# A change to a kernel

A Trainium2 kernel in raw Bass. Each change is traced through the code before it is run; then its result is given, and at the end why.

## The inputs

From the reference program:

~~~python
kernel_name = 'mk_xattn_seq_d2_seqx_r4_2d4f19'
~~~

The reference program's inputs, by name, type and shape:

~~~text
x: float32 [16, 100, 512]
ctx_2048: float32 [16, 361, 512]
mask_Bx1xSxS2_ff0: float32 [16, 1, 100, 361]
mask_BxS2_bf1: bool [16, 361]
L0_xattn_Wq: float32 [512, 512]
L0_xattn_bq: float32 [512]
L0_xattn_Wk: float32 [512, 128]
L0_xattn_bk: float32 [128]
L0_xattn_Wv: float32 [512, 128]
L0_xattn_bv: float32 [128]
L0_xattn_Wo: float32 [512, 512]
L0_xattn_bo: float32 [512]
L0_xattn_gamma: float32 [512]
L0_xattn_beta: float32 [512]
L1_xattn_Wq: float32 [512, 512]
L1_xattn_Wk: float32 [512, 512]
L1_xattn_Wv: float32 [512, 512]
L1_xattn_Wo: float32 [512, 512]
L1_xattn_ln_gamma: float32 [512]
L1_xattn_ln_beta: float32 [512]
L1_xattn_gate: float32 [1]
~~~

## The kernel

This version passes the check below. Parts that the changes do not touch are left out, as marked.

~~~python
from contextlib import ExitStack
import concourse.bass as bass
from concourse import mybir
F32 = mybir.dt.float32
F32R = mybir.dt.float32r
U8 = mybir.dt.uint8
ALU = mybir.AluOpType
ACT = mybir.ActivationFunctionType
P = 128
BIG = 3.0e38
def wait_from(engine, semaphore, count):
    if not isinstance(count, int) or count > 0:
        engine.wait_ge(semaphore, count)
def two_layer_cross_attention(nc, x_rows, x_cols, ctx_rows, ctx_cols, mask0, mask1,
                              wq0, wk0, wv0, wo0, wq1, wk1, wv1, wo1, columns, rows, identity, repeat, out):
    NB, T, D = x_rows.shape
    S = ctx_rows.shape[1]
    C = D // P
    KVH, HD0 = 8, 16
    GR = D // (KVH * HD0)
    HD1 = 32
    SC = 3
    SP = -(-S // SC)
    SE = S + (S & 1)
    SW = 364
    NH = 48
# ... lines 27 to 31 left out
    NPR = 6
# ... lines 33 to 35 left out
    with ExitStack() as ctx:
        def sb(name, shape, dt=F32):
            return ctx.enter_context(nc.sbuf_tensor(name, shape, dt))
        def sem(name):
            return ctx.enter_context(nc.semaphore(name))
        WQ0 = sb("WQ0", [P, C, D])
        WO0 = sb("WO0", [P, C, D])
        WQ1 = sb("WQ1", [P, C, D])
        WO1 = sb("WO1", [P, C, D])
        WK0h, WK0l = sb("WK0h", [P, C, P], F32R), sb("WK0l", [P, C, P], F32R)
        WV0h, WV0l = sb("WV0h", [P, C, P], F32R), sb("WV0l", [P, C, P], F32R)
        WK1h, WK1l = sb("WK1h", [P, C, D], F32R), sb("WK1l", [P, C, D], F32R)
        WV1h, WV1l = sb("WV1h", [P, C, D], F32R), sb("WV1l", [P, C, D], F32R)
        COLS = sb("COLS", [P, GR + 1 + 2 * C])
        BQ0, BK0, G1, B1 = (COLS[:, 0:GR], COLS[:, GR:GR + 1], COLS[:, GR + 1:GR + 1 + C],
                            COLS[:, GR + 1 + C:GR + 1 + 2 * C])
        ROWS = sb("ROWS", [P, P + 3 * D + 1])
        BV0, BO0, G0, B0 = (ROWS[:, 0:P], ROWS[:, P:P + D], ROWS[:, P + D:P + 2 * D], ROWS[:, P + 2 * D:P + 3 * D])
        GT = ROWS[:, P + 3 * D:P + 3 * D + 1]
        ident = sb("ident", [P, P])
        mhalf = sb("mhalf", [P, SC])
        AT = sb("AT", [P, C, SW])
        TH, TL = sb("TH", [P, C, SW], F32R), sb("TL", [P, C, SW], F32R)
# ... lines 59 to 65 stand in the diff
        KHL = sb("KHL", [P, 2, SW], F32R)
        V0T = sb("V0T", [P, SC * SP])
        K0S = sb("K0S", [P, 4, SW], F32R)
        V0P = sb("V0P", [P, SC, KVH, 3 * HD0])
        XT = sb("XT", [P, C, T])
        QHL = sb("QHL", [P, 2, GR, T], F32R)
        Q1S = sb("Q1S", [P, NJ, C, T], F32R)
        RP = sb("RP", [P, 2, P], F32R)
        Q0S = sb("Q0S", [P, 4, GR, T], F32R)
        MK0, MU, MK1 = sb("MK0", [P, S]), sb("MU", [P, S], U8), sb("MK1", [P, S])
        PR = sb("PR", [P, NPR, SW])
        MN, SM = sb("MN", [P, NH]), sb("SM", [P, NH])
# ... lines 78 to 83 left out
        SX = sb("SX", [P, C, P])
        RI = SX[:, :, :].rearrange("p a b -> p (a b)")
        OT = sb("OT", [P, C, T])
# ... lines 87 to 93 stand in the diff
        k1_scr = nc.dram_tensor("k1_scr", (2, 2, P, 2, SW), F32, kind="Internal").ap()
        q_scr = nc.dram_tensor("q_scr", (2, P, GR * T), F32, kind="Internal").ap()
        SCO = ctx.enter_context(nc.psum_tensor("SCO", [P, 3, 512], F32))
        TP = ctx.enter_context(nc.psum_tensor("TP", [P, 2, 512], F32))
        OA = ctx.enter_context(nc.psum_tensor("OA", [P, 512], F32))
        PJ = ctx.enter_context(nc.psum_tensor("PJ", [P, 2, 512], F32))
# ... lines 100 to 102 left out
        l_ct, l_nat, l_xt, l_xn = sem("l_ct"), sem("l_nat"), sem("l_xt"), sem("l_xn")
        l_mk0, l_mk1 = sem("l_mk0"), sem("l_mk1")
        kst, kld, qld = ([sem(f"{n}{par}") for par in range(2)] for n in ("kst", "kld", "qld"))
        k1st, k1ld = ([sem(f"{n}{half}") for half in range(2)] for n in ("k1st", "k1ld"))
        qst, ost, l_id = sem("qst"), sem("ost"), sem("l_id")
        rep_id, rep_mm, rep_act, rep_dve = sem("rep_id"), sem("rep_mm"), sem("rep_act"), sem("rep_dve")
        k0w_h, v0w_h, k1w_h, v1w_h = sem("k0w_h"), sem("v0w_h"), sem("k1w_h"), sem("v1w_h")
        k0w_l, v0w_l, k1w_l, v1w_l, w_q0 = sem("k0w_l"), sem("v0w_l"), sem("k1w_l"), sem("v1w_l"), sem("w_q0")
# ... lines 111 to 119 stand in the diff
        q0_mm, q0_h, q0_l = sem("q0_mm"), sem("q0_h"), sem("q0_l")
        v0_mm, v0_t, v0_tr, v0_ev = sem("v0_mm"), sem("v0_t"), sem("v0_tr"), sem("v0_ev")
        c_st, c_mv, c_ve, c_rs = sem("c_st"), sem("c_mv"), sem("c_ve"), sem("c_rs")
        k1_mm, k1_h, k1_l = sem("k1_mm"), sem("k1_h"), sem("k1_l")
        v1_mm, v1_ev = sem("v1_mm"), sem("v1_ev")
        mk1_a, mk1_b = sem("mk1_a"), sem("mk1_b")
        scored, shifted, prob = sem("scored"), sem("shifted"), sem("prob")
        pt_mm, pt_act, pt_dve = sem("pt_mm"), sem("pt_act"), sem("pt_dve")
        rcp, sums_x = sem("rcp"), sem("sums_x")
        pv, sums_t, inv, attn = sem("pv"), sem("sums_t"), sem("inv"), sem("attn")
        xb, out0_mm, res, y_st, y_mv, y_ve, y_rs = (sem("xb"), sem("out0_mm"), sem("res"), sem("y_st"),
                                                    sem("y_mv"), sem("y_ve"), sem("y_rs"))
        y_n, y_ok, yt_mm, yt_ev = sem("y_n"), sem("y_ok"), sem("yt_mm"), sem("yt_ev")
        q1_mm, q1_h, q1_l, out1_mm, fin = sem("q1_mm"), sem("q1_h"), sem("q1_l"), sem("out1_mm"), sem("fin")
        met_dve, met_pool, met_sp = sem("met_dve"), sem("met_pool"), sem("met_sp")
        def spans(counts):
            ends = {}
            at = 0
            for k in sorted(counts):
# ... lines 139 to 158 stand in the diff
                return pt_dve, DVE_OUTS * b + (p + 3) // 4
# ... lines 160 to 166 left out
        def _(sp):
# ... lines 168 to 198 left out
            def store_keys1(b, m):
                sp.wait_ge(k1_h, 4 * b + m + 1)
                sp.wait_ge(k1_l, 4 * b + m + 1)
                dst = k1_scr[:, m // 2, :, m % 2, :].rearrange("h p s -> p h s")
                sp.dma_start(dst, K1HL[:, m % 2, :, :].bitcast(F32)).then_inc(k1st[m // 2], 16)
            def load_keys1(b, half):
                sp.wait_ge(k1st[half], 32 * b + 32)
                for term in range(4):
                    src = k1_scr[term % 2, half].rearrange("(j d) m f -> d j (m f)", d=HD1)
                    dst = K1S[32 * term:32 * term + 32, :, 2 * half:2 * half + 2, :].bitcast(F32)
                    sp.dma_start(dst.rearrange("d j m s -> d j (m s)"), src).then_inc(k1ld[half], 16)
# ... lines 210 to 233 left out
            sp.wait_ge(wk_c, C)
# ... lines 235 to 241 stand in the diff
                sp.wait_ge(ct_l2, 2 * b + 2)
# ... lines 243 to 245 left out
                sp.dma_start(MU[0:T, :], mask1[b + 1].partition_broadcast(T)).then_inc(l_mk1, 16)
# ... lines 247 to 279 stand in the diff
        @block.tensor
        def _(pe):
            def mm3(dst, wh, wl, xh, xl, start, stop):
                pe.matmul(dst, wh, xh, start=start, stop=False)
                pe.matmul(dst, wl, xh, start=False, stop=False)
                return pe.matmul(dst, wh, xl, start=False, stop=stop)
            def mm3_step(term, dst, wh, wl, xh, xl, start, stop):
                w, x = ((wh, xh), (wl, xh), (wh, xl))[term]
                return pe.matmul(dst, w, x, start=start and term == 0, stop=stop and term == 2)
# ... lines 289 to 313 stand in the diff
                last.then_inc(v0_tr, 1)
# ... lines 315 to 359 left out
            def sums_transposed(b, u):
                dst = OA[:, 2 * T:4 * T] if u < 2 else PJ[:, 1, :]
                pe.wait_ge(sums_x, 3 * b + u + 1)
                for m in range(2 if u < 2 else C):
                    last = pe.transpose(dst[:, m * T:(m + 1) * T], SX[0:T, m, :], ident[0:T, 0:T])
# ... lines 365 to 371 stand in the diff
                    half, c = divmod(i, C)
                    cols = slice(half * (D // 2), (half + 1) * (D // 2))
                    last = pe.matmul(PJ[0:T, 1, cols], OT[:, c, :], WO1[:, c, cols], start=c == 0, stop=c == C - 1)
# ... lines 375 to 379 left out
            def keys1(q, i):
                m, c, term = i // (3 * C), i // 3 % C, i % 3
                cols = slice(m * P, (m + 1) * P)
                last = mm3_step(term, PJ[:, K1_BANK[m], 0:SW], WK1h[:, c, cols], WK1l[:, c, cols], TH[:, c, :],
# ... lines 384 to 399 stand in the diff
            pe.wait_ge(ct_h, 2)
            pe.wait_ge(ct_l2, 2)
            keys0(range(6))
            pe.wait_ge(ct_l, 1)
# ... lines 404 to 417 left out
            last.then_inc(kb_mm, 1)
            pe.wait_ge(wk_g, C)
            for c in range(C):
# ... lines 421 to 452 stand in the diff
                        for G in range(2):
                            pe.wait_ge(kld[G], 32 * b + 32)
                            pe.wait_ge(qld[G], 64 * b + 64)
                        pe.wait_ge(v0_ev, b + 1)
                    for k in (2 * p, 2 * p + 1):
                        if k >= 3 or not first:
                            pe.wait_ge(prob, NH * b + k - 2)
                        score(b, k)
                    if p in PV1_TAIL and not first:
# ... lines 462 to 474 stand in the diff
                        out1(b - 1, range(*OUT1_STEPS[p]))
                    if p >= 2:
                        transpose_probs(b, p - 2)
# ... lines 478 to 518 stand in the diff
                    r = slice(32 * j, 32 * j + 32)
                    for hl in range(2):
                        last = pe.matmul(REP_BANK[j], RP[r, hl, :], QHL[r, hl, :, :].rearrange("p m t -> p (m t)"),
# ... lines 522 to 537 stand in the diff
                        if k >= 35:
# ... lines 539 to 568 stand in the diff
            batch(0, True, True)
            with pe.Fori(1, NB - 1) as b:
# ... lines 571 to 580 left out
        def _(dve):
            def split_ctx(q, c):
                dve.wait_ge(l_ct, 16 * q + 16)
                dve.tensor_copy(TH[:, c, :], AT[:, c, :]).then_inc(ct_h, 1)
                dve.wait_ge(ct_h, 2 * q + c + 1)
                dve.tensor_tensor(TL[:, c, :], AT[:, c, :], TH[:, c, :].bitcast(F32), ALU.subtract).then_inc(ct_l2, 1)
            def split_ctx_high(q):
# ... lines 588 to 600 stand in the diff
                dve.wait_ge(v0_tr, q + 1)
                dve.tensor_tensor(V0P[0:SP, :, :, HD0:2 * HD0],
                                  bank[0:SP, 0:SC * P].rearrange("p (s h d) -> p s h d", s=SC, h=KVH),
                                  BV0[0:SP, :].rearrange("p (h d) -> p h d", h=KVH).unsqueeze(1)
                                  .to_broadcast([SP, SC, KVH, HD0]), ALU.add)\
                    .then_inc(v0_ev, 1)
            def ctx_stats(q, s):
                if s == 0:
                    dve.wait_ge(l_nat, 32 * q + 32)
                dve.bn_stats(CST[0:SP, s, :], NAT[0:SP, s, :]).then_inc(c_st, 1)
            def ctx_mean(q):
                dve.wait_ge(c_st, 3 * q + 3)
                wait_from(dve, c_ve, q)
                dve.sem_inc(met_dve, 1)
                for s in range(SC):
# ... lines 616 to 623 stand in the diff
            def shift(b, k):
                dve.wait_ge(scored, NH * b + k + 1)
# ... lines 626 to 654 left out
            def unit_outputs(b, u):
# ... lines 656 to 659 left out
                dve.tensor_tensor(dst.rearrange("p c t -> p (c t)"), OA[:, 0:n], RI[:, 0:n], ALU.mult)\
                    .then_inc(attn, 1)
# ... lines 662 to 667 stand in the diff
            dve.memset(V1[:, SC - 1, :], 0.0).then_inc(nat_zero, 1)
            dve.memset(RSB[:, :], 1.0).then_inc(pad_zero, 1)
            dve.memset(ONES[:, :], 1.0).then_inc(pad_zero, 1)
# ... lines 671 to 676 left out
            for c in range(2):
                split_ctx(0, c)
            dve.wait_ge(v0w_h, 1)
# ... lines 680 to 686 stand in the diff
            dve.wait_ge(k0_mm, 1)
            keys0_low(0)
            queries0_low(0)
            dve.wait_ge(kb_mm, 1)
# ... lines 691 to 698 left out
            dve.wait_ge(pool_zero, 3)
# ... lines 700 to 712 stand in the diff
                    if p % 4 == 0 and (p > 0 or not first):
                        if p > 0:
# ... lines 715 to 722 stand in the diff
                        repeat_sums(b - 1, 2)
                    if p == 5 and not first:
# ... lines 725 to 745 stand in the diff
                dve.sem_inc(met_dve, 1)
# ... lines 747 to 751 left out
                dve.wait_ge(y_rs, b + 1)
# ... lines 753 to 763 stand in the diff
                    dve.wait_ge(rep_mm, 4 * b + j + 1)
                    dve.tensor_copy(Q1S[:, j, :, :].rearrange("p m t -> p (m t)"), REP_BANK[j]).then_inc(rep_dve, 1)
                dve.wait_ge(mk1_b, b + 1)
# ... lines 767 to 783 stand in the diff
            batch(NB - 1, False, False)
            probs_out(NB - 1, NPAIR - 3)
            repeat_sums(NB - 1, 2)
            unit_outputs(NB - 1, 2)
            result(NB - 1)
        @block.scalar
# ... lines 790 to 805 stand in the diff
                wait_from(act, pt_mm, NPAIR * b + k // 2 - 2)
                act.activation(PR[0:T, k % NPR, 0:S], SCO[0:T, k % 3, 0:S], ACT.Exp, bias=MN[0:T, k:k + 1],
                               scale=-1.0, accum_out=SM[0:T, k:k + 1]).then_inc(prob, 1)
# ... lines 809 to 822 left out
            def values1(b, s, bank):
                act.wait_ge(v1_mm, 3 * b + s + 1)
                act.activation(V1[0:SP, s, :], bank, ACT.Copy, scale=CRS[0:SP, s:s + 1]).then_inc(v1_ev, 1)
            def keys1_high(b, m, first):
                act.wait_ge(k1_b, 4 * b + m + 1)
                if m >= 2:
                    act.wait_ge(k1st[0], 32 * b + 32)
                elif not first:
                    act.wait_ge(k1st[1], 32 * b)
                act.activation(K1HL[:, m % 2, 0, :], K1F[:, :], ACT.Copy).then_inc(k1_h, 1)
# ... lines 833 to 852 left out
            act.activation(GT, GT, ACT.Tanh).then_inc(gate_t, 1)
            values0_copied(0, SCO[:, 2, :])
            act.wait_ge(l_v1, 16)
# ... lines 856 to 871 stand in the diff
# ... lines 872 to 880 left out
                    if p == 5 and not first:
# ... lines 882 to 922 stand in the diff
            batch(NB - 1, False, False)
            exps(NB - 1, NH - 2)
# ... lines 925 to 929 left out
        def _(pool):
            def split_ctx_low(q):
                pool.wait_ge(ct_h2, q + 1)
                pool.tensor_tensor(TL[:, 2:4, :], AT[:, 2:4, :], TH[:, 2:4, :].bitcast(F32), ALU.subtract)\
                    .then_inc(ct_l, 1)
            def ctx_rstd(q):
                pool.wait_ge(c_mv, 3 * q + 3)
                pool.sem_inc(met_pool, 1)
                pool.tensor_scalar(CVE[0:SP, :], CMV[0:SP, :, 1], EPS1, None, ALU.add).then_inc(c_ve, 1)
                pool.wait_ge(c_ve, q + 1)
# ... lines 940 to 946 stand in the diff
            def keys1_low(b, m):
                pool.wait_ge(k1_f, 4 * b + m + 1)
                pool.tensor_tensor(K1F[:, :], K1F[:, :], KB[:, m:m + 1].to_broadcast([P, SW]), ALU.add)\
                    .then_inc(k1_b, 1)
# ... lines 951 to 959 stand in the diff
            pool.memset(PR[:, :, :], 0.0).then_inc(pool_zero, 1)
# ... lines 961 to 975 stand in the diff
                pool.tensor_scalar(MK1[0:T, :], MU[0:T, :], -1.0, BIG, ALU.add, ALU.mult).then_inc(mk1_a, 1)
# ... lines 977 to 1000 stand in the diff
            batch(NB - 1, False)
def kernel(**inputs):
# ... lines 1003 to 1006 left out
    D, C, KVH, HD, GR = 512, 4, 8, 16, 4
# ... lines 1008 to 1043 left out
~~~

## The check

Each version is built for the chip and then run in the instruction-level simulator with its race detector on. The run must end, and the outputs must be finite and agree with the reference within bounds. A version can fail by a data race, a semaphore race, a deadlock, NaN or inf, wrong values, a read of memory that it has not written, or a refusal by the build. The simulator fills memory that was never written with NaN and refuses most reads of bytes that still belong to an earlier tile.

## Change 1, to the kernel above

~~~diff
--- before.py
+++ after.py
@@ -59,7 +59,8 @@
         CST, CMV, CVE, CRS = sb("CST", [P, SC, 6]), sb("CMV", [P, SC, 2]), sb("CVE", [P, SC]), sb("CRS", [P, SC])
         K1HL = sb("K1HL", [P, 2, 2, SW], F32R)
         K1F = sb("K1F", [P, SW])
-        RSB, KB, VB, ONES = sb("RSB", [P, SW]), sb("KB", [P, C]), sb("VB", [P, D]), sb("ONES", [P, P])
+        RSB, KB, VBC, GB, ONES = (sb("RSB", [P, SW]), sb("KB", [P, C]), sb("VBC", [P, C]), sb("GB", [P, D]),
+                                  sb("ONES", [P, P]))
         K1S = sb("K1S", [P, NJ, C, SW], F32R)
         V1 = sb("V1", [P, SC, D])
         NAT = V1
@@ -87,7 +88,6 @@
         R0, Y = sb("R0", [P, D]), sb("Y", [P, D])
         YST, YMV, YVE, YRS = sb("YST", [P, 6]), sb("YMV", [P, 2]), sb("YVE", [P, 1]), sb("YRS", [P, 1])
         YT = OT
-        BREP = Y[:, :].rearrange("p (c n) -> p c n", c=C)
         WK1_raw = PT_flat[:, 0:C * D].rearrange("p (c n) -> p c n", c=C)
         WV1_raw = PT_flat[:, WV1_AT:WV1_AT + C * D].rearrange("p (c n) -> p c n", c=C)
         k_scr = nc.dram_tensor("k_scr", (2, 2, P // 2, SW), F32, kind="Internal").ap()
@@ -111,9 +111,10 @@
         gate_t, w_q0b, pad_zero, nat_zero = sem("gate_t"), sem("w_q0b"), sem("pad_zero"), sem("nat_zero")
         wk_g, wk_cm, wk_c, wv_g, wv_cm, wv_c = (sem("wk_g"), sem("wk_cm"), sem("wk_c"), sem("wv_g"), sem("wv_cm"),
                                                 sem("wv_c"))
-        kb_mm, kb_ev, brep, vb_mm, vb_ev = sem("kb_mm"), sem("kb_ev"), sem("brep"), sem("vb_mm"), sem("vb_ev")
-        dg, rs_mm, rs_ev, k1_f, k1_b, v1_b = (sem("dg"), sem("rs_mm"), sem("rs_ev"), sem("k1_f"),
-                                              sem("k1_b"), sem("v1_b"))
+        kb_mm, kb_ev, vb_ev, vb_rep, gb_mm, gb_ev = (sem("kb_mm"), sem("kb_ev"), sem("vb_ev"), sem("vb_rep"),
+                                                     sem("gb_mm"), sem("gb_ev"))
+        dg, rs_mm, rs_ev, k1_f, k1_b, y_b = (sem("dg"), sem("rs_mm"), sem("rs_ev"), sem("k1_f"),
+                                              sem("k1_b"), sem("y_b"))
         pool_zero = sem("pool_zero")
         ct_h, ct_h2, ct_l, ct_l2, th_free = sem("ct_h"), sem("ct_h2"), sem("ct_l"), sem("ct_l2"), sem("th_free")
         k0_mm, k0_h, k0_l = sem("k0_mm"), sem("k0_h"), sem("k0_l")
@@ -139,20 +140,17 @@
                 ends[k] = (at, at + counts[k])
                 at += counts[k]
             return ends
-        K1_EARLY = spans({22: 3, 23: 4})
+        K1_CHAIN = 2 * 3 * C - 12
+        K1_EARLY = spans({17: 4, 18: 4, 19: 4, 20: 3, 21: 3, 22: 3, 23: 3})
+        K1_EARLY = {p: (i + K1_CHAIN, j + K1_CHAIN) for p, (i, j) in K1_EARLY.items()}
         K1_AHEAD = K1_EARLY[23][1]
-        K1_LATE = spans({0: 3, 1: 2, 2: 2, 3: 1, 4: 1, 5: 4, 6: 2, 7: 2, 9: 2, 10: 3, 11: 2, 12: 3, 13: 4, 14: 4,
-                         15: 2, 16: 4})
+        K1_LATE = spans({1: 3, 2: 6, 5: 3})
         K1_STEPS = {p: (i + K1_AHEAD, j + K1_AHEAD) for p, (i, j) in K1_LATE.items()}
-        Q0_STEPS = {16: (0, 6), 17: (6, 16)}
-        K0_STEPS = {16: (0, 6), 18: (6, 12)}
-        V0_STEPS = {20: (0, 6), 21: (6, 12)}
-        OUT1_STEPS = {6: (0, 2), 7: (2, 4), 8: (4, 6), 9: (6, 8)}
-        PV0_PARTS = {8: (0, 0, 2), 10: (0, 2, 3), 11: (1, 0, 2), 12: (1, 2, 3), 15: (2, 0, 2)}
+        V1_STEPS = spans({8: 2, 9: 4, 10: 6, 11: 4, 12: 5, 13: 6, 14: 5, 15: 4})
+        OUT1_STEPS = {6: (0, 3), 7: (3, 5), 8: (5, 8)}
+        PV0_PARTS = {7: (0, 0, 2), 9: (0, 2, 3), 11: (1, 0, 2), 12: (1, 2, 3), 15: (2, 0, 2)}
         PV1_TAIL = {0: (4, 2, 4), 1: (4, 4, 6), 3: (5, 0, 3), 4: (5, 3, 6)}
-        K1_BANK = (0, 0, 0, 1)
-        K1_SCALED = {2: 0, 8: 1, 14: 2}
-        K1_SPLIT = {3: 0, 9: 1, 15: 2}
+        K1_BANK = (0, 1, 0, 0)
         REP_BANK = (SCO[:, 2, 0:C * T], TP[:, 0, 0:C * T], TP[:, 1, 0:C * T], SCO[:, 0, 0:C * T])
         def copied_out(b, p):
             if p % 4 == 1:
@@ -235,7 +233,11 @@
             sp.dma_start(WQ1[:, :, :], wq1).then_inc(l_o, 16)
             sp.wait_ge(wv_c, C)
             sp.dma_start(WO1[:, :, :], wo1).then_inc(l_o, 16)
+            store_keys1(0, 0)
+            store_keys1(0, 1)
             def batch(b, first):
+                wait_from(sp, scored, NH * b - 8)
+                load_keys1(b, 0)
                 sp.wait_ge(q0_mm, b + 1)
                 sp.dma_start(XT[:, :, :], x_cols[b + 1]).then_inc(l_xt, 16)
                 sp.wait_ge(ct_l, b + 1)
@@ -247,33 +249,31 @@
                 wait_from(sp, pv, NHALF * b)
                 sp.wait_ge(c_st, 3 * b + 3)
                 load_ctx_rows(b + 1)
-                store_keys1(b, 0)
-                store_keys1(b, 1)
-                load_keys1(b, 0)
+                store_keys1(b, 2)
+                store_keys1(b, 3)
+                load_keys1(b, 1)
                 if not first:
                     sp.wait_ge(fin, b)
                     sp.dma_start(out[b - 1], R0[0:T, :]).then_inc(ost, 16)
                     sp.wait_ge(ost, 16 * b)
                     sp.dma_start(R0[0:T, :], x_rows[b]).then_inc(l_xn, 16)
-                store_keys1(b, 2)
-                store_keys1(b, 3)
-                load_keys1(b, 1)
                 sp.wait_ge(shifted, NH * b + 32)
                 sp.dma_start(MK0[0:T, :], mask0[b + 1]).then_inc(l_mk0, 16)
                 spread_heads0(b + 1)
+                store_keys1(b + 1, 0)
+                store_keys1(b + 1, 1)
             batch(0, True)
             with sp.Fori(1, NB - 1) as b:
                 batch(b, False)
-            store_keys1(NB - 1, 0)
-            store_keys1(NB - 1, 1)
+            sp.wait_ge(scored, NH * (NB - 1) - 8)
             load_keys1(NB - 1, 0)
+            store_keys1(NB - 1, 2)
+            store_keys1(NB - 1, 3)
+            load_keys1(NB - 1, 1)
             sp.wait_ge(fin, NB - 1)
             sp.dma_start(out[NB - 2], R0[0:T, :]).then_inc(ost, 16)
             sp.wait_ge(ost, 16 * (NB - 1))
             sp.dma_start(R0[0:T, :], x_rows[NB - 1]).then_inc(l_xn, 16)
-            store_keys1(NB - 1, 2)
-            store_keys1(NB - 1, 3)
-            load_keys1(NB - 1, 1)
             sp.wait_ge(fin, NB)
             sp.dma_start(out[NB - 1], R0[0:T, :]).then_inc(ost, 16)
             sp.wait_ge(ost, 16 * NB)
@@ -289,25 +289,25 @@
             def keys0(steps=range(3 * C)):
                 for i in steps:
                     c, term = divmod(i, 3)
-                    last = mm3_step(term, PJ[:, 1, 0:SW], WK0h[:, c, :], WK0l[:, c, :], TH[:, c, :], TL[:, c, :],
+                    last = mm3_step(term, PJ[:, 0, 0:SW], WK0h[:, c, :], WK0l[:, c, :], TH[:, c, :], TL[:, c, :],
                                     c == 0, c == C - 1)
                     if i == 3 * C - 1:
                         last.then_inc(k0_mm, 1)
             def queries0(steps=range(GR * C)):
                 for i in steps:
                     g, c = divmod(i, C)
-                    last = pe.matmul(PJ[:, 0, g * T:(g + 1) * T], WQ0[:, c, g * P:(g + 1) * P],
+                    last = pe.matmul(PJ[:, 1, g * T:(g + 1) * T], WQ0[:, c, g * P:(g + 1) * P],
                                      XT[:, c, :], start=c == 0, stop=c == C - 1)
                     if i == GR * C - 1:
                         last.then_inc(q0_mm, 1)
-            def values0(bank=PJ[:, 0, :], steps=range(3 * C)):
+            def values0(bank=PJ[:, 1, :], steps=range(3 * C)):
                 for i in steps:
                     c, term = divmod(i, 3)
                     last = mm3_step(term, bank[:, 0:SW], WV0h[:, c, :], WV0l[:, c, :], TH[:, c, :], TL[:, c, :],
                                     c == 0, c == C - 1)
                     if i == 3 * C - 1:
                         last.then_inc(v0_mm, 1)
-            def values0_transposed(q, bank=PJ[:, 0, :]):
+            def values0_transposed(q, bank=PJ[:, 1, :]):
                 pe.wait_ge(v0_t, q + 1)
                 for c in range(SC):
                     last = pe.transpose(bank[0:SP, c * P:(c + 1) * P], V0T[:, c * SP:(c + 1) * SP], ident[:, :])
@@ -365,7 +365,7 @@
                 last.then_inc(sums_t, 1)
             def out0(b):
                 for c in range(C):
-                    last = pe.matmul(PJ[0:T, 1, :], OT[:, c, :], WO0[:, c, :], start=c == 0, stop=c == C - 1)
+                    last = pe.matmul(SCO[0:T, 2, :], OT[:, c, :], WO0[:, c, :], start=c == 0, stop=c == C - 1)
                 last.then_inc(out0_mm, 1)
             def out1(b, steps):
                 for i in steps:
@@ -384,16 +384,16 @@
                                 TL[:, c, :], c == 0, c == C - 1)
                 if i % (3 * C) == 3 * C - 1:
                     last.then_inc(k1_mm, 1)
-            V1_BANK = (PJ[0:SP, 0, :], SCO[0:SP, 0, :], SCO[0:SP, 1, :])
+            V1_BANK = (PJ[0:SP, 0, :], PJ[0:SP, 1, :], PJ[0:SP, 0, :])
             def values1(b, steps):
                 for i in steps:
-                    s, c = divmod(i, C)
+                    s, c, term = i // (3 * C), i // 3 % C, i % 3
                     rows = slice(s * SP, (s + 1) * SP)
-                    last = mm3(V1_BANK[s], TH[:, c, rows], TL[:, c, rows], WV1h[:, c, :], WV1l[:, c, :],
-                               c == 0, c == C - 1)
-                    if c == C - 1:
+                    last = mm3_step(term, V1_BANK[s], TH[:, c, rows], TL[:, c, rows], WV1h[:, c, :], WV1l[:, c, :],
+                                    c == 0, c == C - 1)
+                    if i % (3 * C) == 3 * C - 1:
                         last.then_inc(v1_mm, 1)
-                    elif s == SC - 1:
+                    elif s == SC - 1 and term == 2:
                         last.then_inc(th_free, 1)
             pe.wait_ge(pad_zero, 1)
             pe.wait_ge(k0w_l, 1)
@@ -421,32 +421,47 @@
                 last = pe.matmul(SCO[:, 0, :], ONES[:, :], WQ1[:, c, :], start=c == 0, stop=c == C - 1)
             last.then_inc(wk_cm, 1)
             pe.wait_ge(l_v1, 16)
-            pe.wait_ge(brep, 1)
-            for c in range(C):
-                last = pe.matmul(TP[:, 0, :], BREP[:, c, :], WV1_raw[:, c, :], start=c == 0, stop=c == C - 1)
-            last.then_inc(vb_mm, 1)
+            for m in range(C):
+                for c in range(C):
+                    last = pe.matmul(TP[:, 0, m:m + 1], WV1_raw[:, c, m * P:(m + 1) * P], B1[:, c:c + 1],
+                                     start=c == 0, stop=c == C - 1)
+            last.then_inc(kb_mm, 1)
             pe.wait_ge(wv_g, C)
             for c in range(C):
                 last = pe.matmul(SCO[:, 1, :], ONES[:, :], WO1[:, c, :], start=c == 0, stop=c == C - 1)
             last.then_inc(wv_cm, 1)
             pe.wait_ge(k1w_l, 1)
-            pe.wait_ge(q0_l, 4)
             for i in range(K1_AHEAD):
+                if i == 0:
+                    pe.wait_ge(k0_l, 1)
+                elif i == 3 * C:
+                    pe.wait_ge(q0_l, 4)
+                elif i == 6 * C:
+                    pe.wait_ge(k1_f, 1)
                 keys1(0, i)
             pe.wait_ge(wv_c, C)
             pe.wait_ge(kb_ev, 1)
             pe.wait_ge(vb_ev, 1)
             pe.wait_ge(rs_ev, 1)
-            def keys1_steps(b, first, p):
+            def keys1_steps(b, p):
                 for i in range(*K1_STEPS.get(p, (0, 0))):
-                    if i in (3 * C, 6 * C):
-                        pe.wait_ge(k1_f, 4 * b + i // (3 * C))
-                    elif i == 9 * C:
+                    if i == 9 * C:
+                        pe.wait_ge(k1_f, 4 * b + 3)
+                    keys1(b, i)
+            def values1_steps(b, first, p):
+                for i in range(*V1_STEPS.get(p, (0, 0))):
+                    if i == 0:
+                        pe.wait_ge(k1_f, 4 * b + 4)
                         if first:
-                            pe.wait_ge(k0_l, 1)
+                            pe.wait_ge(v1w_l, 1)
+                    elif i == 3 * C:
+                        if first:
+                            pe.wait_ge(k1_f, 2)
                         else:
                             pe.wait_ge(fin, b)
-                    keys1(b, i)
+                    elif i == 6 * C:
+                        pe.wait_ge(v1_ev, 3 * b + 1)
+                    values1(b, (i,))
             def batch(b, first, more):
                 for p in range(L0P):
                     if p == 0:
@@ -462,13 +477,15 @@
                         h, i, j = PV1_TAIL[p]
                         out_half(b - 1, h, range(i, j))
                         if p == 4:
+                            pe.wait_ge(k1_f, 4 * b + 2)
                             sums_transposed(b - 1, 2)
                     if p in PV0_PARTS:
                         h, i, j = PV0_PARTS[p]
                         out_half(b, h, range(i, j))
                         if p == 12:
                             sums_transposed(b, 0)
-                    keys1_steps(b, first, p)
+                    keys1_steps(b, p)
+                    values1_steps(b, first, p)
                     if p in OUT1_STEPS and not first:
                         if p == 6:
                             pe.wait_ge(attn, 3 * b)
@@ -478,41 +495,49 @@
                     elif not first:
                         transpose_probs(b - 1, NPAIR - 2 + p)
                 out_half(b, 2, range(2, 3))
-                keys1_steps(b, first, 16)
+                if more:
+                    pe.wait_ge(l_xt, 16 * b + 32)
+                    pe.wait_ge(v1_ev, 3 * b + 2)
+                    queries0(range(4))
                 transpose_probs(b, 14)
-                pe.wait_ge(k1_f, 4 * b + 3)
-                if first:
-                    pe.wait_ge(v1w_l, 1)
-                values1(b, range(2))
+                if more:
+                    queries0(range(4, 10))
                 transpose_probs(b, 15)
-                values1(b, range(2, 3))
+                if more:
+                    queries0(range(10, 16))
                 out_half(b, 3, range(3))
                 sums_transposed(b, 1)
-                values1(b, range(3, 4))
-                pe.wait_ge(k1_f, 4 * b + 4)
+                if more:
+                    pe.wait_ge(v1_ev, 3 * b + 3)
+                    pe.wait_ge(ct_l2, 2 * b + 4)
+                    keys0(range(6))
                 pe.wait_ge(attn, 3 * b + 2)
                 if first:
                     pe.wait_ge(l_o, 160)
                     pe.wait_ge(rep_id, 1)
                 out0(b)
-                pe.wait_ge(prob, NH * b + 31)
-                values1(b, range(4, 8))
-                pe.wait_ge(prob, NH * b + 32)
-                values1(b, range(8, 9))
+                if more:
+                    pe.wait_ge(ct_h2, b + 2)
+                    pe.wait_ge(ct_l, b + 2)
+                    keys0(range(6, 12))
+                    pe.wait_ge(q0_l, 4 * b + 8)
+                    values0(steps=range(8))
                 pe.wait_ge(y_ok, b + 1)
                 for c in range(C):
-                    last = pe.transpose(PJ[:, 1, c * T:(c + 1) * T], Y[0:T, c * P:(c + 1) * P], ident[0:T, 0:T])
+                    last = pe.transpose(SCO[:, 0, c * T:(c + 1) * T], Y[0:T, c * P:(c + 1) * P], ident[0:T, 0:T])
                 last.then_inc(yt_mm, 1)
-                values1(b, range(9, 10))
-                pe.wait_ge(v1_ev, 3 * b + 1)
+                if more:
+                    values0(steps=range(8, 12))
                 pe.wait_ge(yt_ev, b + 1)
                 for m in range(C):
                     for c in range(C):
-                        last = pe.matmul(PJ[:, 0, m * T:(m + 1) * T], WQ1[:, c, m * P:(m + 1) * P], YT[:, c, :],
+                        last = pe.matmul(SCO[:, 1, m * T:(m + 1) * T], WQ1[:, c, m * P:(m + 1) * P], YT[:, c, :],
                                          start=c == 0, stop=c == C - 1)
                 last.then_inc(q1_mm, 1)
-                values1(b, range(10, 12))
-                pe.wait_ge(v1_ev, 3 * b + 2)
+                if more:
+                    pe.wait_ge(k0_l, b + 2)
+                    for i in range(K1_CHAIN):
+                        keys1(b + 1, i)
                 pe.wait_ge(q1_h, b + 1)
                 pe.wait_ge(q1_l, b + 1)
                 for j in range(NJ):
@@ -522,16 +547,12 @@
                                          start=hl == 0, stop=hl == 1)
                     last.then_inc(rep_mm, 1)
                 if more:
-                    pe.wait_ge(l_xt, 16 * b + 32)
+                    values0_transposed(b + 1)
                 for p in range(L0P, NPAIR):
                     if p == 16:
-                        if more:
-                            queries0(range(*Q0_STEPS[p]))
                         pe.wait_ge(rep_act, 2 * b + 2)
                         pe.wait_ge(rep_dve, 2 * b + 2)
                         pe.wait_ge(k1ld[0], 64 * b + 64)
-                    elif p == 17:
-                        pe.wait_ge(v1_ev, 3 * b + 3)
                     elif p == 20:
                         pe.wait_ge(k1ld[1], 64 * b + 64)
                     for k in (2 * p, 2 * p + 1):
@@ -539,30 +560,25 @@
                             pe.wait_ge(prob, NH * b + k - 2)
                         score(b, k)
                     if p == 23:
-                        pe.wait_ge(v1_b, 3 * b + 3)
                         if more:
                             pe.wait_ge(rs_ev, b + 2)
+                        if first:
+                            pe.wait_ge(gb_ev, 1)
                         out_half(b, 4, range(2))
-                    if more and p in Q0_STEPS and p > 16:
-                        queries0(range(*Q0_STEPS[p]))
-                    if more and p in K0_STEPS:
-                        if p == 16:
-                            pe.wait_ge(ct_l2, 2 * b + 4)
-                        else:
-                            pe.wait_ge(ct_h2, b + 2)
-                            pe.wait_ge(ct_l, b + 2)
-                        keys0(range(*K0_STEPS[p]))
-                    if more and p == 19:
+                    if more and p == 17:
                         rstd_rows(b + 1)
-                    if more and p in V0_STEPS:
-                        if p == 20:
-                            pe.wait_ge(q0_l, 4 * b + 8)
-                        values0(steps=range(*V0_STEPS[p]))
+                    if first and p == 20:
+                        pe.wait_ge(vb_rep, 1)
+                        pe.wait_ge(rs_ev, 2)
+                        for c in range(C):
+                            last = pe.matmul(OA[:, :], SX[:, c, :], WO1[:, c, :], start=c == 0, stop=c == C - 1)
+                        last.then_inc(gb_mm, 1)
                     if more and p in K1_EARLY:
-                        if p == 22:
-                            pe.wait_ge(k0_l, b + 2)
-                            values0_transposed(b + 1, PJ[:, 1, :])
                         for i in range(*K1_EARLY[p]):
+                            if i == 3 * C:
+                                pe.wait_ge(v0_ev, b + 2)
+                            elif i == 6 * C:
+                                pe.wait_ge(k1_f, 4 * b + 5)
                             keys1(b + 1, i)
                     if p >= 18:
                         transpose_probs(b, p - 2)
@@ -588,13 +604,13 @@
                 dve.tensor_copy(TH[:, 2:4, :], AT[:, 2:4, :]).then_inc(ct_h2, 1)
             def keys0_low(q):
                 dve.wait_ge(k0_h, q + 1)
-                dve.scalar_tensor_tensor(out=KHL[:, 1, :], in0=PJ[:, 1, 0:SW], scalar=BK0[:, 0:1],
+                dve.scalar_tensor_tensor(out=KHL[:, 1, :], in0=PJ[:, 0, 0:SW], scalar=BK0[:, 0:1],
                                          in1=KHL[:, 0, :].bitcast(F32), op0=ALU.add, op1=ALU.subtract)\
                     .then_inc(k0_l, 1)
             def queries0_low(q):
                 for g in range(GR):
                     dve.wait_ge(q0_h, 4 * q + 4)
-                    dve.scalar_tensor_tensor(out=QHL[:, 1, g, :], in0=PJ[:, 0, g * T:(g + 1) * T],
+                    dve.scalar_tensor_tensor(out=QHL[:, 1, g, :], in0=PJ[:, 1, g * T:(g + 1) * T],
                                              scalar=BQ0[:, g:g + 1], in1=QHL[:, 0, g, :].bitcast(F32),
                                              op0=ALU.add, op1=ALU.subtract).then_inc(q0_l, 1)
             def values0(q, bank=PJ[:, 1, :]):
@@ -616,8 +632,7 @@
                     dve.bn_aggr(CMV[0:SP, s, :], CST[0:SP, s, :]).then_inc(c_mv, 1)
             def keys1_scaled(b, m):
                 dve.wait_ge(k1_mm, 4 * b + m + 1)
-                if m >= 1 or not isinstance(b, int) or b > 0:
-                    dve.wait_ge(k1_l, 4 * b + m)
+                wait_from(dve, k1_l, 4 * b + m)
                 if m == 0:
                     dve.wait_ge(rs_ev, b + 1)
                 dve.tensor_tensor(K1F[:, :], PJ[:, K1_BANK[m], 0:SW], RSB[:, :], ALU.mult).then_inc(k1_f, 1)
@@ -662,6 +677,7 @@
             def result(b):
                 dve.wait_ge(gate_t, 1)
                 dve.wait_ge(out1_mm, b + 1)
+                dve.wait_ge(y_b, b + 1)
                 dve.scalar_tensor_tensor(out=R0[0:T, :], in0=PJ[0:T, 1, :], scalar=GT[0:T, 0:1], in1=Y[0:T, :],
                                          op0=ALU.mult, op1=ALU.add).then_inc(fin, 1)
             dve.memset(AT[:, :, S:SW], 0.0).then_inc(pad_zero, 1)
@@ -680,7 +696,6 @@
             dve.tensor_tensor(flat(WV0l), V1_flat[:, C * P:2 * C * P], flat(WV0h).bitcast(F32), ALU.subtract)\
                 .then_inc(v0w_l, 1)
             dve.wait_ge(l_sm, 16)
-            dve.tensor_copy(BREP, B1.unsqueeze(2).to_broadcast([P, C, P])).then_inc(brep, 1)
             for s in range(SC):
                 ctx_stats(0, s)
             ctx_mean(0)
@@ -700,13 +715,15 @@
             dve.wait_ge(l_row, 16)
             values0(0, SCO[:, 2, :])
             dve.wait_ge(wv_cm, 1)
-            dve.wait_ge(vb_mm, 1)
+            dve.wait_ge(kb_mm, 2)
             for c in range(C):
                 dve.scalar_tensor_tensor(out=WV1_raw[:, c, :], in0=SCO[:, 1, :], scalar=-1.0 / D,
                                          in1=WO1[:, c, :], op0=ALU.mult, op1=ALU.add)\
                     .then_inc(wv_c, 1)
             dve.wait_ge(l_rp, 16)
             dve.tensor_copy(RP[:, :, :], SX[:, 0:2, :]).then_inc(rep_id, 1)
+            keys1_scaled(0, 0)
+            keys1_scaled(0, 1)
             def batch(b, first, more):
                 dve.wait_ge(l_mk0, 16 * b + 16)
                 for p in range(L0P):
@@ -715,8 +732,10 @@
                             probs_out(b, p - 3)
                         else:
                             probs_out(b - 1, NPAIR - 3)
-                    if p in K1_SCALED:
-                        keys1_scaled(b, K1_SCALED[p])
+                    if p == 0:
+                        keys1_scaled(b, 2)
+                    elif p == 6:
+                        keys1_scaled(b, 3)
                     for k in (2 * p, 2 * p + 1):
                         shift(b, k)
                     if p == 1 and not first:
@@ -725,21 +744,32 @@
                         unit_outputs(b - 1, 2)
                     if p == 9:
                         repeat_sums(b, 0)
-                    if p == 10 and not first:
+                    if p == 9 and not first:
                         result(b - 1)
                     if p == 13:
                         unit_outputs(b, 0)
-                    if more and p in (11, 12, 13):
-                        ctx_stats(b + 1, p - 11)
-                    if more and p == 14:
+                    if more and p == 9:
+                        ctx_stats(b + 1, 0)
+                    if more and p == 10:
+                        ctx_stats(b + 1, 1)
+                        ctx_stats(b + 1, 2)
+                    if more and p == 11:
                         ctx_mean(b + 1)
                 probs_out(b, 13)
+                if more:
+                    dve.wait_ge(v1_mm, 3 * b + 3)
+                    split_ctx_high(b + 1)
                 repeat_sums(b, 1)
-                keys1_scaled(b, 3)
+                if more:
+                    for c in range(2):
+                        dve.wait_ge(th_free, 3 * b + c + 1)
+                        split_ctx(b + 1, c)
                 unit_outputs(b, 1)
+                if more:
+                    queries0_low(b + 1)
                 dve.wait_ge(out0_mm, b + 1)
                 dve.wait_ge(xb, b + 1)
-                dve.tensor_tensor(R0[0:T, :], PJ[0:T, 1, :], R0[0:T, :], ALU.add).then_inc(res, 1)
+                dve.tensor_tensor(R0[0:T, :], SCO[0:T, 2, :], R0[0:T, :], ALU.add).then_inc(res, 1)
                 dve.wait_ge(res, b + 1)
                 dve.bn_stats(YST[0:T, :], R0[0:T, :]).then_inc(y_st, 1)
                 dve.wait_ge(y_st, b + 1)
@@ -753,11 +783,9 @@
                 dve.scalar_tensor_tensor(out=Y[0:T, :], in0=Y[0:T, :], scalar=YRS[0:T, 0:1], in1=B0[0:T, :],
                                          op0=ALU.mult, op1=ALU.add).then_inc(y_ok, 1)
                 if more:
-                    for c in range(2):
-                        dve.wait_ge(th_free, 3 * b + c + 1)
-                        split_ctx(b + 1, c)
+                    keys0_low(b + 1)
                 dve.wait_ge(q1_h, b + 1)
-                dve.tensor_tensor(QHL[:, 1, :, :].rearrange("p m t -> p (m t)"), PJ[:, 0, 0:C * T],
+                dve.tensor_tensor(QHL[:, 1, :, :].rearrange("p m t -> p (m t)"), SCO[:, 1, 0:C * T],
                                   QHL[:, 0, :, :].bitcast(F32).rearrange("p m t -> p (m t)"), ALU.subtract)\
                     .then_inc(q1_l, 1)
                 for j in (1, 3):
@@ -767,17 +795,18 @@
                 for p in range(L0P, NPAIR):
                     if p == 20:
                         probs_out(b, 17)
+                    if more and p == 19:
+                        keys1_scaled(b + 1, 0)
+                    elif more and p == 21:
+                        keys1_scaled(b + 1, 1)
                     for k in (2 * p, 2 * p + 1):
                         shift(b, k)
-                        if k == 32 and more:
-                            dve.wait_ge(v1_mm, 3 * b + 3)
-                            split_ctx_high(b + 1)
-                    if more and p == 18:
-                        queries0_low(b + 1)
-                    if more and p == 19:
-                        keys0_low(b + 1)
-                    if more and p == 22:
+                    if more and p == 16:
                         values0(b + 1)
+                    if first and p == 18:
+                        dve.wait_ge(vb_ev, 1)
+                        dve.wait_ge(inv, 2)
+                        dve.tensor_copy(SX[:, :, :], VBC[:, :].unsqueeze(2).to_broadcast([P, C, P])).then_inc(vb_rep, 1)
             batch(0, True, True)
             with dve.Fori(1, NB - 1) as b:
                 batch(b, False, True)
@@ -790,16 +819,16 @@
         def _(act):
             def keys0_high(q):
                 act.wait_ge(k0_mm, q + 1)
-                act.activation(KHL[:, 0, :], PJ[:, 1, 0:SW], ACT.Identity, bias=BK0[:, 0:1]).then_inc(k0_h, 1)
-            def values0_copied(q, bank=PJ[:, 0, :]):
+                act.activation(KHL[:, 0, :], PJ[:, 0, 0:SW], ACT.Identity, bias=BK0[:, 0:1]).then_inc(k0_h, 1)
+            def values0_copied(q, bank=PJ[:, 1, :]):
                 act.wait_ge(v0_mm, q + 1)
                 wait_from(act, v0_tr, q)
                 act.activation(V0T[:, :], bank[:, 0:SC * SP], ACT.Copy).then_inc(v0_t, 1)
             def queries0_high(q):
                 act.wait_ge(q0_mm, q + 1)
-                wait_from(act, rep_mm, 4 * q)
+                wait_from(act, rep_mm, 4 * q - 4)
                 for g in range(GR):
-                    act.activation(QHL[:, 0, g, :], PJ[:, 0, g * T:(g + 1) * T], ACT.Identity,
+                    act.activation(QHL[:, 0, g, :], PJ[:, 1, g * T:(g + 1) * T], ACT.Identity,
                                    bias=BQ0[:, g:g + 1]).then_inc(q0_h, 1)
             def exps(b, k):
                 act.wait_ge(shifted, NH * b + k + 1)
@@ -856,16 +885,17 @@
             for c in range(C):
                 act.activation(WO1[:, c, :], WV1_raw[:, c, :], ACT.Copy, scale=G1[:, c:c + 1])\
                     .then_inc(wv_g, 1)
-            act.wait_ge(kb_mm, 1)
+            act.wait_ge(kb_mm, 2)
             act.activation(KB[:, :], TP[:, 1, 0:C], ACT.Copy).then_inc(kb_ev, 1)
+            act.activation(VBC[:, :], TP[:, 0, 0:C], ACT.Copy).then_inc(vb_ev, 1)
             act.wait_ge(wk_c, C)
             act.activation(flat(WK1h), PT_flat[:, 0:C * D], ACT.Copy).then_inc(k1w_h, 1)
             act.wait_ge(pad_zero, 3)
             rstd_out(0)
-            act.wait_ge(vb_mm, 1)
-            act.activation(VB[:, :], TP[:, 0, :], ACT.Copy).then_inc(vb_ev, 1)
             act.wait_ge(wv_c, C)
             act.activation(flat(WV1h), PT_flat[:, WV1_AT:WV1_AT + C * D], ACT.Copy).then_inc(v1w_h, 1)
+            keys1_high(0, 0, True)
+            keys1_high(0, 1, True)
             def batch(b, first, more):
                 for p in range(L0P + 1):
                     if p > 0:
@@ -882,41 +912,51 @@
                         unit_sums(b - 1, 2, C * T)
                     if p == 13:
                         unit_sums(b, 0, 2 * T)
-                    if p in K1_SPLIT:
-                        keys1_high(b, K1_SPLIT[p], first)
+                    if p == 2:
+                        keys1_high(b, 2, first)
+                    elif p == 7:
+                        keys1_high(b, 3, first)
+                    elif p == 11:
+                        if more:
+                            act.wait_ge(c_st, 3 * b + 6)
+                        values1(b, 0, PJ[0:SP, 0, :])
+                    elif p == 14:
+                        values1(b, 1, PJ[0:SP, 1, :])
                 probs_out(b, 14)
+                values1(b, 2, PJ[0:SP, 0, :])
                 probs_out(b, 15)
                 if more:
-                    act.wait_ge(c_st, 3 * b + 6)
-                values1(b, 0, PJ[0:SP, 0, :])
+                    queries0_high(b + 1)
                 unit_sums(b, 1, 2 * T)
-                keys1_high(b, 3, first)
-                values1(b, 1, SCO[0:SP, 0, :])
+                if more:
+                    keys0_high(b + 1)
                 act.wait_ge(yt_mm, b + 1)
-                act.activation(YT[:, :, :].rearrange("p c t -> p (c t)"), PJ[:, 1, 0:C * T], ACT.Copy)\
+                act.activation(YT[:, :, :].rearrange("p c t -> p (c t)"), SCO[:, 0, 0:C * T], ACT.Copy)\
                     .then_inc(yt_ev, 1)
+                if more:
+                    values0_copied(b + 1)
                 act.wait_ge(q1_mm, b + 1)
-                act.wait_ge(qst, 16 * b + 16)
-                act.activation(QHL[:, 0, :, :].rearrange("p m t -> p (m t)"), PJ[:, 0, 0:C * T], ACT.Copy)\
+                act.wait_ge(qst, 16 * b + (32 if more else 16))
+                act.activation(QHL[:, 0, :, :].rearrange("p m t -> p (m t)"), SCO[:, 1, 0:C * T], ACT.Copy)\
                     .then_inc(q1_h, 1)
                 for j in (0, 2):
                     act.wait_ge(rep_mm, 4 * b + j + 1)
                     act.activation(Q1S[:, j, :, :].rearrange("p m t -> p (m t)"), REP_BANK[j], ACT.Copy)\
                         .then_inc(rep_act, 1)
-                values1(b, 2, SCO[0:SP, 1, :])
                 for p in range(L0P + 1, NPAIR):
                     exps(b, 2 * p - 2)
                     exps(b, 2 * p - 1)
                     if p >= 19 and p != 20:
                         probs_out(b, p - 3)
                     if more and p == 18:
-                        queries0_high(b + 1)
-                    if more and p == 19:
-                        keys0_high(b + 1)
-                    if more and p == 20:
                         rstd_out(b + 1)
-                    if more and p == 22:
-                        values0_copied(b + 1)
+                    elif more and p == 21:
+                        keys1_high(b + 1, 0, False)
+                    elif more and p == 22:
+                        keys1_high(b + 1, 1, False)
+                    if first and p == 21:
+                        act.wait_ge(gb_mm, 1)
+                        act.activation(GB[:, :], OA[:, :], ACT.Copy, scale=GT[:, 0:1]).then_inc(gb_ev, 1)
             batch(0, True, True)
             with act.Fori(1, NB - 1) as b:
                 batch(b, False, True)
@@ -940,7 +980,7 @@
                 pool.tensor_tensor(CRS[0:SP, :], CVE[0:SP, :], mhalf[0:SP, :], ALU.pow).then_inc(c_rs, 1)
             def rstd_diagonal(q):
                 pool.wait_ge(c_rs, q + 1)
-                wait_from(pool, v0_tr, q)
+                pool.wait_ge(v0_tr, q + 1)
                 pool.tensor_tensor(DG[0:SP, :].rearrange("p (s n) -> p s n", s=SC),
                                    ident[0:SP, 0:SP].unsqueeze(1).to_broadcast([SP, SC, SP]),
                                    CRS[0:SP, :].unsqueeze(2).to_broadcast([SP, SC, SP]), ALU.mult).then_inc(dg, 1)
@@ -951,9 +991,6 @@
                 pool.wait_ge(k1_h, 4 * b + m + 1)
                 pool.tensor_tensor(K1HL[:, m % 2, 1, :], K1F[:, :], K1HL[:, m % 2, 0, :].bitcast(F32),
                                    ALU.subtract).then_inc(k1_l, 1)
-            def values1_shifted(b, s):
-                pool.wait_ge(v1_ev, 3 * b + s + 1)
-                pool.tensor_tensor(V1[0:SP, s, :], V1[0:SP, s, :], VB[0:SP, :], ALU.add).then_inc(v1_b, 1)
             pool.memset(V0P[:, :, :, :], 0.0).then_inc(pool_zero, 1)
             pool.memset(mhalf[:, :], -0.5).then_inc(pool_zero, 1)
             split_ctx_low(0)
@@ -961,15 +998,16 @@
             pool.wait_ge(pool_zero, 3)
             ctx_rstd(0)
             pool.wait_ge(l_id, 16)
-            pool.wait_ge(v0_tr, 1)
             rstd_diagonal(0)
             pool.wait_ge(kb_ev, 1)
             pool.wait_ge(l_row, 16)
             pool.wait_ge(v1w_h, 1)
             pool.tensor_tensor(flat(WV1l), PT_flat[:, WV1_AT:WV1_AT + C * D], flat(WV1h).bitcast(F32), ALU.subtract)\
                 .then_inc(v1w_l, 1)
+            keys1_low(0, 0)
+            keys1_low(0, 1)
             def batch(b, more):
-                keys1_low(b, 0)
+                keys1_low(b, 2)
                 pool.wait_ge(l_mk1, 16 * b + 16)
                 wait_from(pool, shifted, NH * b)
                 pool.sem_inc(met_pool, 1)
@@ -977,24 +1015,25 @@
                 pool.wait_ge(mk1_a, b + 1)
                 pool.sem_inc(met_pool, 1)
                 pool.tensor_scalar(MK1[0:T, :], MK1[0:T, :], BIG, None, ALU.mult).then_inc(mk1_b, 1)
-                keys1_low(b, 1)
-                keys1_low(b, 2)
+                keys1_low(b, 3)
                 pool.wait_ge(l_xn, 16 * b + 16)
                 pool.tensor_tensor(R0[0:T, :], R0[0:T, :], BO0[0:T, :], ALU.add).then_inc(xb, 1)
-                keys1_low(b, 3)
+                if more:
+                    split_ctx_low(b + 1)
+                    pool.wait_ge(v1_ev, 3 * b + 3)
+                    ctx_rstd(b + 1)
                 pool.wait_ge(y_mv, b + 1)
                 pool.sem_inc(met_pool, 1)
                 pool.tensor_scalar(YVE[0:T, :], YMV[0:T, 1:2], EPS0, None, ALU.add).then_inc(y_ve, 1)
                 pool.wait_ge(y_ve, b + 1)
                 pool.tensor_tensor(YRS[0:T, :], YVE[0:T, :], mhalf[0:T, 0:1], ALU.pow).then_inc(y_rs, 1)
-                values1_shifted(b, 0)
-                values1_shifted(b, 1)
-                if more:
-                    split_ctx_low(b + 1)
-                    pool.wait_ge(v1_ev, 3 * b + 3)
-                    ctx_rstd(b + 1)
+                if more:
                     rstd_diagonal(b + 1)
-                values1_shifted(b, 2)
+                    keys1_low(b + 1, 0)
+                    keys1_low(b + 1, 1)
+                pool.wait_ge(yt_mm, b + 1)
+                pool.wait_ge(gb_ev, 1)
+                pool.tensor_tensor(Y[0:T, :], Y[0:T, :], GB[0:T, :], ALU.add).then_inc(y_b, 1)
             batch(0, True)
             with pool.Fori(1, NB - 1) as b:
                 batch(b, True)
~~~

### Trace

1. The diff in order.
- Buffers: VB and the BREP view of Y go; VBC [P,4] and GB [P,512] come. Semaphores brep, vb_mm, v1_b go; vb_rep, gb_mm, gb_ev, y_b come.
- Schedules: K1_CHAIN = 12, K1_EARLY over p 17 to 23, K1_LATE over p 1, 2, 5, V1_STEPS over p 8 to 15, K1_BANK (0,1,0,0).
- SP: K1S and k1_scr traffic is reordered.
- PE: keys0 to PJ0; queries0/values0 to PJ1; out0 to SCO2, YT to SCO0, q1 to SCO1. Next-batch projections move earlier; a GB matmul goes into OA.
- DVE, ACT, Pool: matching evacuations move; VB addition is replaced by `Y + GB`.

2. Does the folded bias keep its value? `VBC[:, m]` is the sum over c of WV1_raw[:,c,m-block].T @ B1[:,c]. SX repeats it across columns, so OA = VB @ WO1 in every row. ACT scales by GT, Pool adds to Y, and result is PJ1*GT + Y. Normalised probabilities sum to one, so a constant added to V gives this term. The four N=1 groups in TP0 run one after another; each start clears bits, not finished data. DVE alters WV1_raw only after `kb_mm, 2`. The algebra agrees, given OT and WO1 share chunk order.

3. Is WO1 final when GB reads it? PE waited `l_o, 160` in batch 0 before out0, ahead of p=20. OA was read by unit 1, and `attn, 3*b+2` covers that; `rs_ev, 2` precedes the write too. `out_half(b, 4, ...)` at p=23 waits `gb_ev, 1`. OA is covered.

4. SX/RI: DVE writes SX at p=18 after unit_outputs(0,1), its own last reader. Could repeat_sums in batch 1 overwrite it before the matmul reads it? DVE's first shift of batch 1 waits scored 49, issued by PE after gb_mm. The Trainium skill's TensorE page says matmuls complete in program order, so it cannot.

5. Y: Pool's add waits `yt_mm` (PE finished reading) and gb_ev; result waits `y_b, b+1`. The next write of Y by DVE follows that result in its queue. The last batch has y_b = NB. GT was written by ACT long before; ACT has since waited on shifted values that depend on its own later prob increments.

6. K1 counts. Setup runs i = 0..35: i=0 waits k0_l 1 (PJ0), i=12 waits q0_l 4 (PJ1), i=24 waits k1_f 1 (PJ0 again). DVE keys1_scaled(0,0) needs k1_mm 1 and rs_ev 1, neither needing later PE work in the printed lines. For b+1: the chain does 0..11; p17-19 do 12..23; p20-23 do 24..35. i=12 waits v0_ev b+2, incremented by DVE at p=16; i=24 waits k1_f 4b+5, DVE p=19. LATE does 36..47 at p 1, 2, 5 after k1_f 4b+3, DVE p=0. Total 48.

7. K1F and K1HL: DVE scaling waits k1_l 4b+m, after ACT and Pool read K1F. ACT m=0,1 of b+1 waits k1st[1] = 32(b+1); m=2,3 waits k1st[0] = 32b+32. DVE p=21 needs k1_l 4b+5, which needs ACT's keys1_high(b+1,0) at its p=21; ACT before it needs exps 40, 41, shifted at DVE p=20. No ring.

8. K1S: load half 0 of b waits scored 48b-8 = 48(b-1)+40, the last of k 32..39. Could a store into k1_scr half 0 for b+1 overtake the load of b? Its k1_h follows DVE p=19, after shift k=32, whose score PE issued after `k1ld[0], 64*b+64`. Half 1 is guarded the same way by p=20 before the next batch's m=2. The tail waits 48(NB-1)-8 and repeats the order.

9. V1: steps accumulate 2, 6, 12, 16, 21, 27, 32, 36. s=0 (PJ0) waits k1_f 4b+4, DVE p=6. s=1 (PJ1) at p=11 waits fin b, DVE p=9 after out1 finished at PE p=8. s=2 (PJ0) at p=13 waits v1_ev 3b+1, ACT p=11. ACT there waits c_st 3b+6, from DVE p 9-10, which needs SP's NAT load after pv of b-1, done by PE p=4. V1 writes thus follow both old readers and NAT statistics. CRS is rewritten only after v1_ev 3b+3.

10. The last batch has no v1_ev 3b+3 wait on PE, and v1_b's wait is gone. Is V1[2] ready at p=23? ACT issues values1(b,2) before unit_sums(b,1); `attn, 3*b+2` depends on that inv. ACT is strict FIFO per the Trainium skill's TensorE page, and attn was waited before out0. Ordered.

11. TH/TL: th_free rises three times at s=2, term 2, c=0..2; DVE split c waits 3b+c+1; the high half waits v1_mm 3b+3. keys1(b,3) ended at p=5. Pool's TL[2:4] follows ct_h2.

12. PJ1: after v1_ev 3b+2, queries0; values0 waits q0_l 4b+8; keys1 m=1 waits v0_ev; sums_transposed(b-1,2) waits k1_f 4b+2; out1 waits attn 3b. PJ0: keys0 waits v1_ev 3b+3, keys1 waits k0_l b+2. SCO: out0 in bank 2 follows attn 3b+2, hence all 32 exps; SCO0 and SCO1 likewise. y_ok covers DVE's SCO2 read, yt_ev SCO0, q1_l SCO1 before rep and scores 32-34. The Trainium skill's PSUM page calls for guarding by bank, and each handover has a guard.

13. QHL: queries0_high(b+1) waits rep_mm 4b, the last readers (batch b-1). q1 of b then waits qst 16b+32. Can this hang? SP reaches the store after shifted 48b+32, fin b and k1 stores of p≤7; any k0_l it needs comes from DVE's keys0_low, placed before `q1_h`. No cycle. spread_heads0 is left out.

14. DG: rstd_diagonal waits v0_tr b+2; PE transposes after rep, which needs no DG. rstd_rows at p=17, rstd_out at ACT p=18, keys1_scaled at p=19 run forwards. RSB's old reader ended at DVE p=6. Pool's batch-0 gb_ev wait follows keys1_low(1,1), which ACT p=22 needs; the waits right before gb_mm's matmuls are for vb_rep and rs_ev 2. It drains.

15. The riskiest new accesses are the early QHL rewrite, closed by `act.wait_ge(qst, 16 * b + (32 if more else 16))`, and GB's use of OA, closed by `pe.wait_ge(gb_ev, 1)`. No fault was found; the forecast is a pass, with residual doubt in hidden helpers.

Verdict before the run: it passes the check (chance of passing: 82 in 100).

### Result

The version failed with a data race.

~~~text
RaceCondition: Single-core race (core 0)
READ(AT) without proper synchronization with prior op WRITE(AT) that updates l_ct to 32, but this READ only waited on l_ct >= 16. The prior op is SDMA packets on HWDGE queue of SP (qSPDynamicHW) engines 0,1,2,3,4,5,6,7,8,9,10,11,12,13,14,15 (#48 on engine 0).
Prior Instruction I-120 :  SP DMACopy wait:S[ct_l2]>=2 out=[dt.float32@AT_set:[[1456, 128], [364, 4], [1, 361]]] in=[dt.float32@ctx_cols_set+184832:[[361, 512], [1, 1], [1, 361]]] queue=qSPDynamicHW mode=Copy oob_is_err=True cce_op=AluOpType.bypass single_packet=False ant_dge_precooked=False  update:S[l_ct]+=16
Current Instruction I-2626 : DVE TensorCopy wait:S[v1_mm]>=3 out=[dt.float32r@TH_set+728:[[1456, 128], [1, 728]]] in=[dt.float32@AT_set+728:[[1456, 128], [1, 728]]]  update:S[ct_h2]++1
~~~

## Trying a fix

The prior operation is SP's load of the second batch's columns into AT, behind `ct_l2 >= 2`, which raises `l_ct` to 32. The current one is DVE's copy of AT[:, 2:4, :] in `split_ctx_high(1)`; its printed wait is `v1_mm >= 3`, and DVE had only waited for 16 on `l_ct`. Formerly this copy ran at k == 32, after `split_ctx(b + 1, c)` had waited for `16 * (b + 1) + 16`. The change calls it before both `split_ctx` calls, while its body has no load wait. `v1_mm` orders the old TH readers, not the arrival of AT. The repair must supply `16 * q + 16` before the copy. Inside the helper it covers every call and keeps the new order. `split_ctx` has its wait, and Pool's low half follows `ct_h2`.

~~~diff
--- before.py
+++ after.py
@@ -602,4 +602,5 @@
                 dve.tensor_tensor(TL[:, c, :], AT[:, c, :], TH[:, c, :].bitcast(F32), ALU.subtract).then_inc(ct_l2, 1)
             def split_ctx_high(q):
+                dve.wait_ge(l_ct, 16 * q + 16)
                 dve.tensor_copy(TH[:, 2:4, :], AT[:, 2:4, :]).then_inc(ct_h2, 1)
             def keys0_low(q):
~~~

For q = 1 the added wait is for 32, the full count of the reported load. SP issues that load after `q0_mm`, `ct_l` and `ct_l2` of the current batch, all complete before this DVE copy, so no ring forms. The next load waits for the current splits, so the count cannot run ahead. No storage or increment is added. The remaining risk is a second fault in the reordered projections or in helpers left out. Chance of passing: 83 in 100.

The patched version passed the check.

The pass confirms that `dve.wait_ge(l_ct, 16 * q + 16)` closes the race with nothing behind it that the check finds; the patched version was not run on a chip. The line that issues the AT load is among those left out; the race message shows it behind `ct_l2 >= 2`. Besides the waits the fix names, SP also passes `scored` at `NH * b - 8` and the `k1st[0]` wait of `load_keys1(b, 0)` first; both counts come from work before this copy, so they form no ring either. It cures the fault and keeps the new order whole. It gives up only an overlap of copy and load that was unsafe. Another place would be `dve.wait_ge(l_ct, 16 * b + 32)` in the batch, just before `split_ctx_high(b + 1)`.

## Why change 1 failed

The deciding rule is on the Trainium skill's DMA page: only the full completion increment shows that a DMA's data has landed. Before the change, the l_ct waits of the two earlier `split_ctx` calls, in the same queue, protected the high half. A chip could copy stale context into TH; much work lies between issue and copy, so stale data is perhaps rare; not run.

The trace in hindsight. Step 11 stopped short. Its statement "the high half waits v1_mm 3b+3" is true and settles that the destination is free, but the step never asks who guards the source, AT. The printed context line of `split_ctx_high` shows a copy with no wait, and the new batch order puts it first.

Step 1 compressed the DVE change to "matching evacuations move", so the swap of the two split calls was never set down. Step 15 named the QHL rewrite and OA as the riskiest accesses and missed the reordered AT read. Its doubt about hidden helpers was misplaced, since the deciding lines were printed.

To carry over. When a call moves ahead of another on one queue, list the waits inside each and check that the call now first is still ordered after the DMA that fills its source, by a wait of its own or by one that precedes it, as well as after the last readers of the buffer it overwrites.
